# A change to a kernel

A Trainium2 kernel in raw Bass. Each change is traced through the code before it is run; then its result is given, and at the end why.

## The inputs

From the reference program:

~~~python
kernel_name = 'mk_adj_preln_d2_adj_r2_ccf642'
_drawn_inputs = setup_inputs
def setup_inputs(seed: int=0):
    np.random.seed(seed)
    _w = jnp.asarray
    def _rec_inputs():
        import jax
        import jax.numpy as jnp
        _gk = jax.random.key(seed)
        x = -0.0002928 + 1 * jax.random.normal(jax.random.fold_in(_gk, 1), (32, 256, 256), jnp.float32)
        _a = jax.random.bernoulli(jax.random.fold_in(_gk, 2), 0.0078125, (256, 256))
        _a = jnp.logical_or(_a, jnp.swapaxes(_a, -1, -2))
        _a = jnp.logical_or(_a, jnp.eye(256, dtype=bool))
        adj = _a.astype(jnp.int32)
        return (x, adj)
    x, adj = _rec_inputs()
    def _L0_gnn_setup():
        import jax, jax.numpy as jnp
        import numpy as np
        D_MODEL = 256
        NUM_HEADS = 8
        D_HEAD = D_MODEL // NUM_HEADS
        B, N = (4, 1024)
        key = jax.random.key(seed)
        ks = jax.random.split(key, 10)
        s = 1.0 / np.sqrt(D_MODEL)
        inp = {'h': jax.random.normal(ks[0], (B, N, D_MODEL), dtype=jnp.float32), 'adj': jax.random.randint(ks[1], (N, N), 0, 2, dtype=jnp.int32), 'Wq': jax.random.uniform(ks[2], (D_MODEL, D_MODEL), jnp.float32, -s, s), 'bq': jax.random.uniform(ks[3], (D_MODEL,), jnp.float32, -s, s), 'Wk': jax.random.uniform(ks[4], (D_MODEL, D_MODEL), jnp.float32, -s, s), 'bk': jax.random.uniform(ks[5], (D_MODEL,), jnp.float32, -s, s), 'Wv': jax.random.uniform(ks[6], (D_MODEL, D_MODEL), jnp.float32, -s, s), 'bv': jax.random.uniform(ks[7], (D_MODEL,), jnp.float32, -s, s), 'Wo': jax.random.uniform(ks[8], (D_MODEL, D_MODEL), jnp.float32, -s, s), 'bo': jax.random.uniform(ks[9], (D_MODEL,), jnp.float32, -s, s)}
        return inp
    _L0_gnn_all = _L0_gnn_setup()
    _L0_gnn_in = {k: v for k, v in _L0_gnn_all.items() if k in ('Wq', 'bq', 'Wk', 'bk', 'Wv', 'bv', 'Wo', 'bo')}
    del _L0_gnn_all
    def _L1_gnn_setup():
        import jax, jax.numpy as jnp
        import numpy as np
        B, K, DIN, DOUT = (32, 64, 256, 256)
        key = jax.random.key(seed)
        k1, k2, k3, k4 = jax.random.split(key, 4)
        x = jax.random.normal(k1, (B, K, DIN), dtype=jnp.float32)
        adj = jax.random.randint(k2, (K, K), 0, 2, dtype=jnp.int32)
        W = jax.random.normal(k3, (DOUT, 2 * DIN), dtype=jnp.float32) * 0.02
        b = jax.random.normal(k4, (DOUT,), dtype=jnp.float32) * 0.02
        return {'x': x, 'adj': adj, 'W': W, 'b': b}
    _L1_gnn_all = _L1_gnn_setup()
    _L1_gnn_in = {k: v for k, v in _L1_gnn_all.items() if k in ('W', 'b')}
    del _L1_gnn_all
    return {'x': x, 'adj': adj, 'L0_gnn_Wq': _L0_gnn_in['Wq'], 'L0_gnn_bq': _L0_gnn_in['bq'], 'L0_gnn_Wk': _L0_gnn_in['Wk'], 'L0_gnn_bk': _L0_gnn_in['bk'], 'L0_gnn_Wv': _L0_gnn_in['Wv'], 'L0_gnn_bv': _L0_gnn_in['bv'], 'L0_gnn_Wo': _L0_gnn_in['Wo'], 'L0_gnn_bo': _L0_gnn_in['bo'], 'L1_gnn_W': _L1_gnn_in['W'], 'L1_gnn_b': _L1_gnn_in['b']}
def setup_inputs(seed=0):
    import zlib
    import numpy as np
    out = dict(_drawn_inputs(seed))
    spreads = {}
    factors = {'L0_gnn_Wq': 6.068,
     'L0_gnn_bq': 8.0,
     'L0_gnn_Wk': 5.908,
     'L0_gnn_bk': 8.0,
     'L0_gnn_bv': 2.725}
    for name, (base, spread) in spreads.items():
        noise = np.random.default_rng([zlib.crc32(name.encode()), seed]).standard_normal(out[name].shape)
        drawn = base * np.exp(spread * noise) if base else spread * noise
        out[name] = jnp.asarray(drawn.astype(out[name].dtype))
    for name, factor in factors.items():
        out[name] = (out[name] * factor).astype(out[name].dtype)
    return out
~~~

## The kernel

This version passes the check below.

~~~python
from contextlib import ExitStack
import concourse.bass as bass
from concourse import mybir
F32 = mybir.dt.float32
F32R = mybir.dt.float32r
I32 = mybir.dt.int32
ALU = mybir.AluOpType
ACT = mybir.ActivationFunctionType
AX_X = mybir.AxisListType.X
P = 128
LN_EPS = 1e-5
MASKED = 1e30
N_DMA = 16
def graph_layers(nc, x, qk_weights, other_weights, biases, bias_rows, adjacency, ident, out):
    B, N, D = x.shape
    TT = N // P
    FC = D // P
    HD = 32
    H = D // HD
    HC = P // HD
    SCALE = float(HD) ** -0.5
    assert TT == 2 and FC == 2 and N == 256 and D == 256
    x_t = x.rearrange("b (t p) f -> b p t f", p=P)
    out_t = out.rearrange("b (t p) f -> b p t f", p=P)
    with ExitStack() as ctx:
        def sb(name, shape, dt=F32):
            return ctx.enter_context(nc.sbuf_tensor(name, shape, dt))
        def ps(name, shape):
            return ctx.enter_context(nc.psum_tensor(name, shape, F32))
        def sem(name):
            return ctx.enter_context(nc.semaphore(name))
        qk_raw = sb("qk_raw", [P, 2 * FC, D])
        other_raw = sb("other_raw", [P, 4 * FC, D])
        wq_raw, wk_raw = (qk_raw[:, FC * i:FC * i + FC] for i in range(2))
        wv_raw, wo_raw, wi_raw, wj_raw = (other_raw[:, FC * i:FC * i + FC] for i in range(4))
        weights = [sb(f"w_{n}", [P, 2, FC, D], F32R) for n in ("q", "k", "v", "o", "i", "j")]
        wq, wk, wv, wo, wi, wj = weights
        wq_scaled = sb("wq_scaled", [P, FC, D])
        bias_cols = sb("bias_cols", [P, 3 * FC])
        bq_raw, bk_s, bv_s = (bias_cols[:, FC * i:FC * i + FC] for i in range(3))
        bq_s = sb("bq_s", [P, FC])
        bv_rep = sb("bv_rep", [P, FC, P])
        bo_b1_rows = sb("bo_b1_rows", [P, 2 * D])
        bo_rows, b1_rows = (bo_b1_rows[:, D * i:D * i + D] for i in range(2))
        adj_both = sb("adj_both", [P, 2 * TT, N], I32)
        adj_i, adjT_i = (adj_both[:, TT * i:TT * i + TT] for i in range(2))
        adj_f = sb("adj_f", [P, TT, N])
        adjT_r = sb("adjT_r", [P, TT, N], F32R)
        mask = sb("mask", [P, TT, N])
        deg = sb("deg", [P, TT])
        out_bias = sb("out_bias", [P, TT, D])
        deg_bias = sb("deg_bias", [P, TT, D])
        idn = sb("idn", [P, P])
        minus_half = sb("minus_half", [P, TT])
        zeros = sb("zeros", [P, P])
        def two(name, shape, dt=F32):
            return [sb(f"{name}_{i}", shape, dt) for i in range(2)]
        X = two("X", [P, TT, D])
        bn1, mv1 = two("bn1", [P, TT, 6]), two("mv1", [P, TT, 2])
        ve1, rs1 = two("ve1", [P, TT]), two("rs1", [P, TT])
        XN = two("XN", [P, TT, D])
        HT = two("HT", [P, 2, FC, N], F32R)
        Q = sb("Q", [P, 2, FC, N], F32R)
        K = sb("K", [P, 2, FC, N], F32R)
        QS = two("QS", [P, HC, FC, N], F32R)
        KS = two("KS", [P, HC, FC, N], F32R)
        V = two("V", [P, TT, D])
        NSM = 4
        SM = sb("SM", [P, NSM, TT, N])
        PR = sb("PR", [P, NSM, TT, N])
        MN = two("MN", [P, H, TT])
        DEN = two("DEN", [P, H, TT])
        RD = two("RD", [P, H, TT])
        RDX = two("RDX", [P, TT, H, HD])
        PT = sb("PT", [P, H, TT, N])
        RS = sb("RS", [P, FC, N])
        OF = two("OF", [P, FC, N])
        OT = two("OT", [P, 2, FC, N], F32R)
        XB = two("XB", [P, TT, D])
        X1 = two("X1", [P, TT, D])
        X1B = two("X1B", [P, TT, D])
        bn2, mv2 = two("bn2", [P, TT, 6]), two("mv2", [P, TT, 2])
        ve2, rs2 = two("ve2", [P, TT]), two("rs2", [P, TT])
        XN2 = two("XN2", [P, TT, D])
        GT = two("GT", [P, 2, FC, N], F32R)
        MJ = two("MJ", [P, 2, TT, D], F32R)
        MIB = two("MIB", [P, TT, D])
        OUT = two("OUT", [P, TT, D])
        S_ps = [ps(f"S_ps_{i}", [P, TT, N]) for i in range(2)]
        PT_ps = [ps(f"PT_ps_{i}", [P, TT, N]) for i in range(2)]
        O_ps = ps("O_ps", [P, FC, N])
        G_ps = [ps(f"G_ps_{i}", [P, 2, N]) for i in range(3)]
        qk_loaded, adj_loaded, ident_loaded, rest_loaded = (
            sem(n) for n in ("qk_loaded", "adj_loaded", "ident_loaded", "rest_loaded"))
        setup_dve = sem("setup_dve")
        hi_ok, split_ok = sem("hi_ok"), sem("split_ok")
        setup_act = sem("setup_act")
        wo_bv_mm = sem("wo_bv_mm")
        zeros_set = sem("zeros_set")
        setup_pool = sem("setup_pool")
        x_loaded = [sem(f"x_loaded_{i}") for i in range(2)]
        xr_loaded = [sem(f"xr_loaded_{i}") for i in range(2)]
        q_stacked = [sem(f"q_stacked_{i}") for i in range(2)]
        k_stacked = [sem(f"k_stacked_{i}") for i in range(2)]
        stored = [sem(f"stored_{i}") for i in range(2)]
        ht_mm, q_mm, k_mm, v_mm, s_mm, t_mm, o_mm, r_mm, y_mm, gt_mm, mi_mm, mj_mm, a_mm = (
            sem(f"{n}_mm") for n in ("ht", "q", "k", "v", "s", "t", "o", "r", "y", "gt", "mi", "mj", "a"))
        hthi_ok, qhi_ok, khi_ok, v_ok, exp_ok, pt_ok, r_ok, othi_ok, gthi_ok, mjhi_ok = (
            sem(n) for n in ("hthi_ok", "qhi_ok", "khi_ok", "v_ok", "exp_ok", "pt_ok", "r_ok", "othi_ok",
                             "gthi_ok", "mjhi_ok"))
        st1_ok, ht_ok, qlo_ok, klo_ok, min_ok, rd_ok, of_ok, x1_ok, st2_ok, xn2_ok, gt_ok, mj_ok, mib_ok, out_ok = (
            sem(n) for n in ("st1_ok", "ht_ok", "qlo_ok", "klo_ok", "min_ok", "rd_ok", "of_ok", "x1_ok",
                             "st2_ok", "xn2_ok", "gt_ok", "mj_ok", "mib_ok", "out_ok"))
        dve_bn1, dve_mv1, dve_bn2, dve_mv2, dve_rd = (
            sem(n) for n in ("dve_bn1", "dve_mv1", "dve_bn2", "dve_mv2", "dve_rd"))
        dve_passed, pool_passed = sem("dve_passed"), sem("pool_passed")
        rs1_ok, xn1_ok, xb_ok, ot_ok, rs2_ok, x1b_ok = (
            sem(n) for n in ("rs1_ok", "xn1_ok", "xb_ok", "ot_ok", "rs2_ok", "x1b_ok"))
        SETUP_DVE = 9
        SETUP_POOL = 3
        WARM_UP = 24
        N_STACK = 3
        AHEAD, BEHIND = 3, 3
        def wait(eng, s, value):
            if isinstance(value, int) and value <= 0:
                return
            eng.wait_ge(s, value)
        def stand_alone(eng, passed):
            eng.sem_inc(passed, 1)
        def pipeline(eng, step):
            def at_number(g):
                return lambda k: (g + k, (g + k) // 2, (g + k) % 2) if 0 <= g + k < B else None
            def at_register(i, base):
                return lambda k: (2 * i + (base + k), i + (base + k) // 2, (base + k) % 2)
            first = 5
            pairs = (B - AHEAD - first) // 2
            for g in range(-AHEAD, first):
                step(at_number(g))
            with eng.Fori(0, pairs) as i:
                step(at_register(i, first))
                step(at_register(i, first + 1))
            for g in range(first + 2 * pairs, B + BEHIND):
                step(at_number(g))
        def run(task, graph, *args):
            if graph is not None:
                task(*graph, *args)
        def is_first(n):
            return isinstance(n, int) and n == 0
        def is_early(n):
            return isinstance(n, int) and n < 2
        block = ctx.enter_context(nc.Block())
        @block.sync
        def _(sp):
            def load_x(n, half, p, early=False):
                if is_early(n) and not early:
                    return
                wait(sp, xn1_ok, n - 1)
                sp.dma_start(X[p][:], x_t[n]).then_inc(x_loaded[p], N_DMA)
            load_x(0, 0, 0, early=True)
            sp.dma_start(qk_raw[:], qk_weights.rearrange("(c p) o -> p c o", p=P)).then_inc(qk_loaded, N_DMA)
            sp.dma_start(bias_cols[:], biases).then_inc(qk_loaded, N_DMA)
            load_x(1, 0, 1, early=True)
            sp.dma_start(idn[:], ident).then_inc(ident_loaded, N_DMA)
            sp.dma_start(adj_both[:], adjacency.rearrange("(t p) n -> p t n", p=P)).then_inc(adj_loaded, N_DMA)
            sp.dma_start(other_raw[:], other_weights.rearrange("(c p) o -> p c o", p=P)
                         ).then_inc(rest_loaded, N_DMA)
            sp.dma_start(bo_b1_rows[:], bias_rows.rearrange("(a f) -> a f", a=1).to_broadcast([P, 2 * D])
                         ).then_inc(rest_loaded, N_DMA)
            def load_residual(n, half, p):
                wait(sp, x1_ok, n - 1)
                sp.dma_start(XB[p][:], x_t[n]).then_inc(xr_loaded[p], N_DMA)
            def stack(p, stacks, parts, order, stacked):
                for row, part in enumerate(order):
                    sp.dma_start(stacks[p][HD * row:HD * row + HD].rearrange("p a c n -> p (a c n)").bitcast(F32),
                                 parts[:, part].rearrange("p c n -> p (c n)").bitcast(F32)
                                 ).then_inc(stacked[p], N_DMA)
            def stack_q(n, half, p):
                wait(sp, s_mm, H * (n - 1))
                sp.wait_ge(qhi_ok, n + 1)
                sp.wait_ge(qlo_ok, n + 1)
                stack(p, QS, Q, (0, 1, 0), q_stacked)
            def stack_k(n, half, p):
                wait(sp, s_mm, H * (n - 1))
                sp.wait_ge(khi_ok, n + 1)
                sp.wait_ge(klo_ok, n + 1)
                stack(p, KS, K, (0, 0, 1), k_stacked)
            def store(n, half, p):
                sp.wait_ge(out_ok, n + 1)
                sp.dma_start(out_t[n], OUT[p][:]).then_inc(stored[p], N_DMA)
            def step(at):
                run(store, at(-3))
                run(load_x, at(+3))
                run(stack_q, at(+1))
                run(load_residual, at(0))
                run(stack_k, at(+1))
            pipeline(sp, step)
            for i in range(2):
                sp.wait_ge(stored[i], N_DMA * (B // 2))
        @block.gpsimd
        def _(pool):
            pool.memset(minus_half[:], -0.5).then_inc(setup_pool, 1)
            for n, stack in enumerate((KS[0], QS[1])):
                pool.wait_ge(setup_pool, n + 1)
                pool.memset(stack[3 * HD:].bitcast(F32), 0.0).then_inc(setup_pool, 1)
            pool.wait_ge(setup_pool, SETUP_POOL)
            def norm_1(n, half, p):
                pool.wait_ge(st1_ok, n + 1)
                pool.tensor_tensor(rs1[p][:], ve1[p][:], minus_half[:], ALU.pow).then_inc(rs1_ok, 1)
                pool.wait_ge(rs1_ok, n + 1)
                wait(pool, ht_mm, n - 1)
                stand_alone(pool, pool_passed)
                for t in range(TT):
                    last = pool.tensor_scalar(XN[p][:, t], X[p][:, t], mv1[p][:, t, 0:1], rs1[p][:, t:t + 1],
                                              ALU.subtract, ALU.mult)
                last.then_inc(xn1_ok, 1)
            def add_out_bias(n, half, p):
                if is_first(n):
                    pool.wait_ge(setup_dve, SETUP_DVE)
                pool.wait_ge(xr_loaded[p], N_DMA * (half + 1))
                pool.tensor_tensor(XB[p][:], XB[p][:], out_bias[:], ALU.add).then_inc(xb_ok, 1)
            def attended_lo(n, half, p):
                pool.wait_ge(othi_ok, n + 1)
                pool.tensor_tensor(OT[p][:, 1], OF[p][:], OT[p][:, 0].bitcast(F32), ALU.subtract
                                   ).then_inc(ot_ok, 1)
            def rsqrt_2(n, half, p):
                pool.wait_ge(st2_ok, n + 1)
                pool.tensor_tensor(rs2[p][:], ve2[p][:], minus_half[:], ALU.pow).then_inc(rs2_ok, 1)
            def add_deg_bias(n, half, p):
                pool.wait_ge(x1_ok, n + 1)
                wait(pool, mib_ok, n - 1)
                pool.tensor_tensor(X1B[p][:], X1[p][:], deg_bias[:], ALU.add).then_inc(x1b_ok, 1)
            def step(at):
                run(rsqrt_2, at(-2))
                run(add_deg_bias, at(-2))
                run(add_out_bias, at(-1))
                run(norm_1, at(+2))
                run(attended_lo, at(-1))
            pipeline(pool, step)
        @block.scalar
        def _(act):
            act.wait_ge(setup_pool, 2)
            act.activation(KS[1][3 * HD:], KS[0][3 * HD:].bitcast(F32), ACT.Copy).then_inc(setup_act, 1)
            act.wait_ge(qk_loaded, N_DMA * 2)
            act.activation(wk[:, 0], wk_raw, ACT.Copy).then_inc(hi_ok, 1)
            act.wait_ge(setup_dve, 3)
            act.activation(wq[:, 0], wq_scaled[:], ACT.Copy).then_inc(hi_ok, 1)
            def other_weights_hi():
                act.wait_ge(rest_loaded, N_DMA * 2)
                for w, raw in ((wv, wv_raw), (wo, wo_raw), (wi, wi_raw), (wj, wj_raw)):
                    act.activation(w[:, 0], raw, ACT.Copy).then_inc(hi_ok, 1)
            def exps(n, half, p, h):
                act.wait_ge(min_ok, H * n + h + 1)
                wait(act, t_mm, H * n + h + 1 - NSM)
                if h == 0:
                    wait(act, rd_ok, n - 1)
                for t in range(TT):
                    last = act.activation(PR[:, h % NSM, t], SM[:, h % NSM, t], ACT.Exp, scale=-1.0,
                                          bias=MN[p][:, h, t:t + 1], accum_out=DEN[p][:, h, t:t + 1])
                last.then_inc(exp_ok, 1)
            def copy_probs(n, half, p, h):
                if h % HC == 0:
                    wait(act, o_mm, FC * (n - 1) + h // HC + 1)
                act.wait_ge(t_mm, H * n + h + 1)
                act.activation(PT[:, h], PT_ps[h % 2][:], ACT.Copy).then_inc(pt_ok, 1)
            def input_hi(n, half, p):
                act.wait_ge(ht_mm, n + 1)
                wait(act, v_mm, n - 1)
                act.activation(HT[p][:, 0], G_ps[2][:], ACT.Relu).then_inc(hthi_ok, 1)
                if is_first(n):
                    other_weights_hi()
            def q_hi(n, half, p):
                act.wait_ge(q_mm, n + 1)
                wait(act, q_stacked[1 - p], N_DMA * N_STACK * (half + p))
                for c in range(FC):
                    last = act.activation(Q[:, 0, c], G_ps[1][:, c], ACT.Identity, bias=bq_s[:, c:c + 1])
                last.then_inc(qhi_ok, 1)
            def k_hi(n, half, p):
                act.wait_ge(k_mm, n + 1)
                wait(act, k_stacked[1 - p], N_DMA * N_STACK * (half + p))
                for c in range(FC):
                    last = act.activation(K[:, 0, c], G_ps[0][:, c], ACT.Identity, bias=bk_s[:, c:c + 1])
                last.then_inc(khi_ok, 1)
            def copy_v(n, half, p):
                act.wait_ge(v_mm, n + 1)
                wait(act, o_mm, FC * (n - 1))
                act.activation(V[p][:], G_ps[0][:], ACT.Copy).then_inc(v_ok, 1)
            def copy_denominators(n, half, p):
                act.wait_ge(r_mm, n + 1)
                wait(act, of_ok, n)
                act.activation(RS[:], G_ps[0][:], ACT.Copy).then_inc(r_ok, 1)
            def attended_hi(n, half, p):
                act.wait_ge(of_ok, n + 1)
                wait(act, y_mm, n - 1)
                act.activation(OT[p][:, 0], OF[p][:], ACT.Copy).then_inc(othi_ok, 1)
            def hidden_hi(n, half, p):
                act.wait_ge(gt_mm, n + 1)
                wait(act, mi_mm, n - 1)
                act.activation(GT[p][:, 0], G_ps[2][:], ACT.Relu).then_inc(gthi_ok, 1)
            def neighbours_hi(n, half, p):
                act.wait_ge(mj_mm, n + 1)
                wait(act, a_mm, n - 1)
                act.activation(MJ[p][:, 0], G_ps[2][:], ACT.Copy).then_inc(mjhi_ok, 1)
            def step(at):
                run(exps, at(0), 2)
                run(copy_denominators, at(-1))
                run(q_hi, at(+1))
                run(copy_probs, at(0), 0)
                run(attended_hi, at(-1))
                run(copy_probs, at(0), 1)
                run(k_hi, at(+1))
                run(exps, at(0), 3)
                run(neighbours_hi, at(-2))
                run(exps, at(0), 4)
                run(copy_probs, at(0), 2)
                run(exps, at(0), 5)
                run(input_hi, at(+2))
                run(copy_probs, at(0), 3)
                run(exps, at(0), 6)
                run(copy_v, at(+1))
                run(copy_probs, at(0), 4)
                run(exps, at(0), 7)
                run(copy_probs, at(0), 5)
                run(exps, at(+1), 0)
                run(copy_probs, at(0), 6)
                run(copy_probs, at(0), 7)
                run(exps, at(+1), 1)
                run(hidden_hi, at(-1))
            pipeline(act, step)
        @block.vector
        def _(dve):
            def row_minima(n, half, p, h):
                dve.wait_ge(s_mm, H * n + h + 1)
                wait(dve, exp_ok, H * n + h + 1 - NSM)
                stand_alone(dve, dve_passed)
                for t in range(TT):
                    last = dve.tensor_tensor_reduce(
                        out=SM[:, h % NSM, t], in0=S_ps[h % 2][:, t], in1=mask[:, t], scale=1.0, scalar=3e38,
                        op0=ALU.add, op1=ALU.min, accum_out=MN[p][:, h, t:t + 1])
                last.then_inc(min_ok, 1)
            def relu_lo(dst, src, ok):
                dve.scalar_tensor_tensor(out=dst[:, 1], in0=src[:], scalar=0.0, in1=dst[:, 0].bitcast(F32),
                                         op0=ALU.max, op1=ALU.subtract).then_inc(ok, 1)
            def biased_lo(dst, src, bias, ok):
                for c in range(FC):
                    last = dve.scalar_tensor_tensor(out=dst[:, 1, c], in0=src[:, c], scalar=bias[:, c:c + 1],
                                                    in1=dst[:, 0, c].bitcast(F32), op0=ALU.add, op1=ALU.subtract)
                last.then_inc(ok, 1)
            def statistics(n, p, src, bn, mv, ve, bn_sem, mv_sem, ok):
                for t in range(TT):
                    last = dve.bn_stats(bn[p][:, t], src[p][:, t])
                last.then_inc(bn_sem, 1)
                dve.wait_ge(bn_sem, n + 1)
                stand_alone(dve, dve_passed)
                for t in range(TT):
                    last = dve.bn_aggr(mv[p][:, t], bn[p][:, t])
                last.then_inc(mv_sem, 1)
                dve.wait_ge(mv_sem, n + 1)
                dve.tensor_scalar(ve[p][:], mv[p][:, :, 1], LN_EPS, None, ALU.add).then_inc(ok, 1)
            def statistics_1(n, half, p, early=False):
                if is_early(n) and not early:
                    return
                dve.wait_ge(x_loaded[p], N_DMA * (half + 1))
                wait(dve, xn1_ok, n - 1)
                statistics(n, p, X, bn1, mv1, ve1, dve_bn1, dve_mv1, st1_ok)
            dve.memset(zeros[:], 0.0).then_inc(zeros_set, 1)
            dve.memset(QS[0][3 * HD:].bitcast(F32), 0.0).then_inc(setup_dve, 1)
            statistics_1(0, 0, 0, early=True)
            dve.wait_ge(qk_loaded, N_DMA * 2)
            dve.tensor_scalar(bq_s[:], bq_raw, -SCALE, None, ALU.mult).then_inc(setup_dve, 1)
            dve.tensor_scalar(wq_scaled[:], wq_raw, -SCALE, None, ALU.mult).then_inc(setup_dve, 1)
            for c in range(FC):
                last = dve.tensor_copy(bv_rep[:, c], bv_s[:, c:c + 1].to_broadcast([P, P]))
            last.then_inc(setup_dve, 1)
            dve.wait_ge(hi_ok, 1)
            dve.tensor_tensor(wk[:, 1], wk_raw, wk[:, 0].bitcast(F32), ALU.subtract).then_inc(split_ok, 1)
            dve.wait_ge(hi_ok, 2)
            dve.wait_ge(setup_dve, 3)
            dve.tensor_tensor(wq[:, 1], wq_scaled[:], wq[:, 0].bitcast(F32), ALU.subtract).then_inc(split_ok, 1)
            statistics_1(1, 0, 1, early=True)
            dve.wait_ge(adj_loaded, N_DMA)
            dve.tensor_copy(adj_f[:], adj_i).then_inc(setup_dve, 1)
            dve.tensor_copy(adjT_r[:], adjT_i).then_inc(setup_dve, 1)
            dve.wait_ge(setup_dve, 5)
            dve.tensor_scalar(mask[:], adj_f[:], 0.0, MASKED, ALU.is_equal, ALU.mult).then_inc(setup_dve, 1)
            dve.tensor_reduce(deg[:], adj_f[:], AX_X, ALU.add).then_inc(setup_dve, 1)
            def other_weights_lo():
                for n, (w, raw) in enumerate(((wv, wv_raw), (wo, wo_raw), (wi, wi_raw), (wj, wj_raw))):
                    dve.wait_ge(hi_ok, n + 3)
                    dve.tensor_tensor(w[:, 1], raw, w[:, 0].bitcast(F32), ALU.subtract).then_inc(split_ok, 1)
                dve.wait_ge(rest_loaded, N_DMA * 2)
                dve.wait_ge(setup_dve, 8)
                for t in range(TT):
                    dve.tensor_scalar(deg_bias[:, t], b1_rows, deg[:, t:t + 1], None, ALU.mult)
                dve.wait_ge(wo_bv_mm, 1)
                for t in range(TT):
                    last = dve.tensor_tensor(out_bias[:, t], O_ps[:, 0], bo_rows, ALU.add)
                last.then_inc(setup_dve, 1)
                dve.wait_ge(setup_dve, SETUP_DVE)
            def input_lo(n, half, p):
                dve.wait_ge(hthi_ok, n + 1)
                relu_lo(HT[p], G_ps[2], ht_ok)
                if isinstance(n, int) and n == 1:
                    other_weights_lo()
            def q_lo(n, half, p):
                dve.wait_ge(qhi_ok, n + 1)
                biased_lo(Q, G_ps[1], bq_s, qlo_ok)
            def k_lo(n, half, p):
                dve.wait_ge(khi_ok, n + 1)
                biased_lo(K, G_ps[0], bk_s, klo_ok)
            def denominators(n, half, p):
                dve.wait_ge(exp_ok, H * (n + 1))
                dve.reciprocal(RD[p][:], DEN[p][:]).then_inc(dve_rd, 1)
                dve.wait_ge(dve_rd, n + 1)
                wait(dve, r_mm, n - 1)
                for t in range(TT):
                    last = dve.tensor_copy(RDX[p][:, t], RD[p][:, :, t:t + 1].to_broadcast([P, H, HD]))
                last.then_inc(rd_ok, 1)
            def normalise(n, half, p):
                dve.wait_ge(r_ok, n + 1)
                dve.wait_ge(o_mm, FC * (n + 1))
                wait(dve, ot_ok, n - 1)
                dve.tensor_tensor(OF[p][:], O_ps[:], RS[:], ALU.mult).then_inc(of_ok, 1)
            def add_input(n, half, p):
                dve.wait_ge(y_mm, n + 1)
                dve.wait_ge(xb_ok, n + 1)
                wait(dve, x1b_ok, n - 1)
                dve.tensor_tensor(X1[p][:], G_ps[1][:], XB[p][:], ALU.add).then_inc(x1_ok, 1)
            def statistics_2(n, half, p):
                dve.wait_ge(x1_ok, n + 1)
                statistics(n, p, X1, bn2, mv2, ve2, dve_bn2, dve_mv2, st2_ok)
            def norm_2(n, half, p):
                dve.wait_ge(rs2_ok, n + 1)
                wait(dve, gt_mm, n - 1)
                for t in range(TT):
                    last = dve.tensor_scalar(XN2[p][:, t], X1[p][:, t], mv2[p][:, t, 0:1], rs2[p][:, t:t + 1],
                                             ALU.subtract, ALU.mult)
                last.then_inc(xn2_ok, 1)
            def hidden_lo(n, half, p):
                dve.wait_ge(gthi_ok, n + 1)
                relu_lo(GT[p], G_ps[2], gt_ok)
            def neighbours_lo(n, half, p):
                dve.wait_ge(mjhi_ok, n + 1)
                dve.tensor_tensor(MJ[p][:, 1], G_ps[2][:], MJ[p][:, 0].bitcast(F32), ALU.subtract
                                  ).then_inc(mj_ok, 1)
            def add_own(n, half, p):
                dve.wait_ge(mi_mm, n + 1)
                dve.wait_ge(x1b_ok, n + 1)
                for t in range(TT):
                    last = dve.scalar_tensor_tensor(out=MIB[p][:, t], in0=G_ps[1][:, t], scalar=deg[:, t:t + 1],
                                                    in1=X1B[p][:, t], op0=ALU.mult, op1=ALU.add)
                last.then_inc(mib_ok, 1)
            def add_aggregate(n, half, p):
                dve.wait_ge(mib_ok, n + 1)
                dve.wait_ge(a_mm, n + 1)
                wait(dve, stored[p], N_DMA * half)
                dve.tensor_tensor(OUT[p][:], G_ps[0][:], MIB[p][:], ALU.add).then_inc(out_ok, 1)
            def step(at):
                run(statistics_1, at(+2))
                run(row_minima, at(0), 2)
                run(row_minima, at(0), 3)
                run(hidden_lo, at(-2))
                run(row_minima, at(0), 4)
                run(normalise, at(-1))
                run(q_lo, at(+1))
                run(row_minima, at(0), 5)
                run(k_lo, at(+1))
                run(row_minima, at(0), 6)
                run(neighbours_lo, at(-2))
                run(add_input, at(-1))
                run(statistics_2, at(-1))
                run(input_lo, at(+2))
                run(row_minima, at(0), 7)
                run(norm_2, at(-1))
                run(add_own, at(-2))
                run(row_minima, at(+1), 0)
                run(row_minima, at(+1), 1)
                run(add_aggregate, at(-2))
                run(denominators, at(0))
            pipeline(dve, step)
        @block.tensor
        def _(pe):
            pe.wait_ge(zeros_set, 1)
            for _ in range(WARM_UP):
                pe.matmul(O_ps[:, 1, :P], zeros[:], zeros[:], start=True, stop=True)
            pe.wait_ge(ident_loaded, N_DMA)
            HI, LO = 0, 1
            PASSES = ((HI, HI), (HI, LO), (LO, HI))
            def by_feature(dst, w, src, mm):
                for c in range(FC):
                    for n, (k, u, v) in enumerate((k, u, v) for k in range(FC) for u, v in PASSES):
                        last = pe.matmul(dst[:, c], w[:, u, k, P * c:P * c + P], src[:, v, k],
                                         start=(n == 0), stop=(n == FC * len(PASSES) - 1))
                last.then_inc(mm, 1)
            def by_token(dst, src, w, mm):
                for t in range(TT):
                    for n, (k, u, v) in enumerate((k, u, v) for k in range(FC) for u, v in PASSES):
                        last = pe.matmul(dst[:, t], src[:, u, k, P * t:P * t + P], w[:, v, k],
                                         start=(n == 0), stop=(n == FC * len(PASSES) - 1))
                last.then_inc(mm, 1)
            def turn(dst, src, mm):
                for c in range(FC):
                    for t in range(TT):
                        last = pe.transpose(dst[:, c, P * t:P * t + P], src[:, t, P * c:P * c + P], idn[:])
                last.then_inc(mm, 1)
            def bank_read(n, *readers):
                for s, away in readers if isinstance(n, int) else readers[:1]:
                    value = n + away + 1
                    wait(pe, s, min(value, B) if isinstance(n, int) else value)
            def project_v_bias():
                pe.wait_ge(rest_loaded, N_DMA * 2)
                pe.wait_ge(setup_dve, 4)
                for c in range(FC):
                    last = pe.matmul(O_ps[:, 0], bv_rep[:, c], wo_raw[:, c], start=(c == 0), stop=(c == FC - 1))
                last.then_inc(wo_bv_mm, 1)
            def turn_input(n, half, p):
                pe.wait_ge(xn1_ok, n + 1)
                bank_read(n, (mj_ok, -4), (gt_ok, -4), (ht_ok, -1))
                turn(G_ps[2], XN[p], ht_mm)
            def project_q(n, half, p):
                if is_first(n):
                    pe.wait_ge(split_ok, 2)
                pe.wait_ge(ht_ok, n + 1)
                bank_read(n, (mib_ok, -4), (x1_ok, -3), (qlo_ok, -1))
                by_feature(G_ps[1], wq, HT[p], q_mm)
            def project_k(n, half, p):
                if is_first(n):
                    pe.wait_ge(split_ok, 1)
                pe.wait_ge(ht_ok, n + 1)
                bank_read(n, (r_ok, -2), (out_ok, -4), (v_ok, -1), (klo_ok, -1))
                by_feature(G_ps[0], wk, HT[p], k_mm)
            def project_v(n, half, p):
                if is_first(n):
                    project_v_bias()
                    pe.wait_ge(split_ok, 3)
                pe.wait_ge(ht_ok, n + 1)
                bank_read(n, (klo_ok, 0), (r_ok, -2), (out_ok, -4), (v_ok, -1))
                by_token(G_ps[0], HT[p], wv, v_mm)
            def scores(n, half, p, h):
                if is_first(n) and h == 0:
                    pe.wait_ge(setup_dve, SETUP_DVE)
                    pe.wait_ge(setup_pool, SETUP_POOL)
                    pe.wait_ge(setup_act, 1)
                if h == 0:
                    pe.wait_ge(q_stacked[p], N_DMA * N_STACK * (half + 1))
                    pe.wait_ge(k_stacked[p], N_DMA * N_STACK * (half + 1))
                wait(pe, min_ok, H * n + h - 1)
                a, c = h % HC, h // HC
                for t in range(TT):
                    last = pe.matmul(S_ps[h % 2][:, t], QS[p][:, a, c, P * t:P * t + P], KS[p][:, a, c],
                                     start=True, stop=True)
                last.then_inc(s_mm, 1)
            def turn_probs(n, half, p, h):
                pe.wait_ge(exp_ok, H * n + h + 1)
                wait(pe, pt_ok, H * n + h - 1)
                for k in range(TT):
                    for t in range(TT):
                        last = pe.transpose(PT_ps[h % 2][:, k, P * t:P * t + P],
                                            PR[:, h % NSM, t, P * k:P * k + P], idn[:])
                last.then_inc(t_mm, 1)
            def weigh(n, half, p, c):
                pe.wait_ge(pt_ok, H * n + HC * (c + 1))
                if c == 0:
                    pe.wait_ge(v_ok, n + 1)
                    wait(pe, of_ok, n)
                for k in range(TT):
                    for a in range(HC):
                        h = HC * c + a
                        last = pe.matmul(O_ps[HD * a:HD * a + HD, c], V[p][:, k, HD * h:HD * h + HD], PT[:, h, k],
                                         start=(k == 0), stop=(k == TT - 1))
                last.then_inc(o_mm, 1)
            def turn_denominators(n, half, p):
                pe.wait_ge(rd_ok, n + 1)
                bank_read(n, (out_ok, -2), (v_ok, 1), (klo_ok, 1), (r_ok, -1))
                for c in range(FC):
                    for t in range(TT):
                        last = pe.transpose(G_ps[0][:, c, P * t:P * t + P], RDX[p][:, t, HC * c:HC * c + HC], idn[:])
                last.then_inc(r_mm, 1)
            def project_out(n, half, p):
                pe.wait_ge(ot_ok, n + 1)
                bank_read(n, (qlo_ok, 2), (mib_ok, -2), (x1_ok, -1))
                by_token(G_ps[1], OT[p], wo, y_mm)
            def turn_hidden(n, half, p):
                pe.wait_ge(xn2_ok, n + 1)
                bank_read(n, (ht_ok, 3), (mj_ok, -1), (gt_ok, -1))
                turn(G_ps[2], XN2[p], gt_mm)
            def neighbours(n, half, p):
                pe.wait_ge(gt_ok, n + 1)
                bank_read(n, (gt_ok, 0), (ht_ok, 3), (mj_ok, -1))
                by_token(G_ps[2], GT[p], wj, mj_mm)
            def own(n, half, p):
                pe.wait_ge(gt_ok, n + 1)
                bank_read(n, (x1_ok, 1), (qlo_ok, 3), (mib_ok, -1))
                by_token(G_ps[1], GT[p], wi, mi_mm)
            def aggregate(n, half, p):
                pe.wait_ge(mj_ok, n + 1)
                bank_read(n, (v_ok, 3), (klo_ok, 3), (r_ok, 1), (out_ok, -1))
                for t in range(TT):
                    for m, (k, v) in enumerate((k, v) for k in range(TT) for v in (HI, LO)):
                        last = pe.matmul(G_ps[0][:, t], adjT_r[:, k, P * t:P * t + P], MJ[p][:, v, k],
                                         start=(m == 0), stop=(m == 2 * TT - 1))
                last.then_inc(a_mm, 1)
            def step(at):
                run(scores, at(0), 2)
                run(scores, at(0), 3)
                run(turn_probs, at(-1), 6)
                run(turn_probs, at(-1), 7)
                run(weigh, at(-1), 0)
                run(turn_hidden, at(-2))
                run(turn_probs, at(0), 0)
                run(turn_denominators, at(-1))
                run(scores, at(0), 4)
                run(weigh, at(-1), 1)
                run(scores, at(0), 5)
                run(turn_probs, at(0), 1)
                run(project_k, at(+1))
                run(neighbours, at(-2))
                run(scores, at(0), 6)
                run(turn_probs, at(0), 2)
                run(scores, at(0), 7)
                run(project_out, at(-1))
                run(turn_input, at(+2))
                run(turn_probs, at(0), 3)
                run(turn_probs, at(0), 4)
                run(project_v, at(+1))
                run(own, at(-2))
                run(scores, at(+1), 0)
                run(aggregate, at(-2))
                run(turn_probs, at(0), 5)
                run(scores, at(+1), 1)
                run(project_q, at(+2))
            pipeline(pe, step)
def kernel(x, adj, L0_gnn_Wq, L0_gnn_bq, L0_gnn_Wk, L0_gnn_bk, L0_gnn_Wv, L0_gnn_bv, L0_gnn_Wo, L0_gnn_bo,
           L1_gnn_W, L1_gnn_b):
    import numpy as np
    import concourse.bacc as bacc
    from concourse.bass_utils import run_bass_kernel_spmd
    def laid(a):
        return np.ascontiguousarray(np.asarray(a))
    D = x.shape[2]
    W1 = np.asarray(L1_gnn_W)
    def by_partition(b):
        return laid(np.asarray(b).reshape(D // P, P).T)
    def dims_first(w):
        w = np.asarray(w)
        return laid(w.reshape(D // P, P // 32, 32, -1).transpose(0, 2, 1, 3).reshape(w.shape))
    arrays = {
        "x": laid(x),
        "qk_weights": laid(np.concatenate([dims_first(L0_gnn_Wq).T, dims_first(L0_gnn_Wk).T])),
        "other_weights": laid(np.concatenate([np.asarray(L0_gnn_Wv).T, np.asarray(L0_gnn_Wo).T,
                                              W1[:, :D].T, W1[:, D:].T])),
        "biases": laid(np.concatenate([by_partition(b) for b in (dims_first(L0_gnn_bq), dims_first(L0_gnn_bk),
                                                                 L0_gnn_bv)], axis=1)),
        "bias_rows": laid(np.concatenate([np.asarray(L0_gnn_bo), np.asarray(L1_gnn_b)])),
        "adjacency": laid(np.concatenate([np.asarray(adj), np.asarray(adj).T])),
        "ident": np.eye(P, dtype=np.float32),
    }
    nc = bacc.Bacc("TRN2", target_bir_lowering=False, num_devices=1)
    args = [nc.dram_tensor(f"in_{n}", a.shape, mybir.dt.from_np(a.dtype), kind="ExternalInput").ap()
            for n, a in arrays.items()]
    out = nc.dram_tensor("out", x.shape, F32, kind="ExternalOutput").ap()
    graph_layers(nc, *args, out)
    r = run_bass_kernel_spmd(nc, [{f"in_{n}": a for n, a in arrays.items()}], core_ids=[0])
    return r.results[0]["out"]
~~~

## The check

Each version is built for the chip and then run in the instruction-level simulator with its race detector on. The run must end, and the outputs must be finite and agree with the reference within bounds. A version can fail by a data race, a semaphore race, a deadlock, NaN or inf, wrong values, a read of memory that it has not written, or a refusal by the build. The simulator fills memory that was never written with NaN and refuses most reads of bytes that still belong to an earlier tile.

## Change 1, to the kernel above

~~~diff
--- before.py
+++ after.py
@@ -191,8 +191,8 @@
                 run(store, at(-3))
                 run(load_x, at(+3))
                 run(stack_q, at(+1))
+                run(stack_k, at(+1))
                 run(load_residual, at(0))
-                run(stack_k, at(+1))
             pipeline(sp, step)
             for i in range(2):
                 sp.wait_ge(stored[i], N_DMA * (B // 2))
@@ -301,13 +301,13 @@
                 wait(act, a_mm, n - 1)
                 act.activation(MJ[p][:, 0], G_ps[2][:], ACT.Copy).then_inc(mjhi_ok, 1)
             def step(at):
+                run(q_hi, at(+1))
                 run(exps, at(0), 2)
+                run(k_hi, at(+1))
                 run(copy_denominators, at(-1))
-                run(q_hi, at(+1))
                 run(copy_probs, at(0), 0)
                 run(attended_hi, at(-1))
                 run(copy_probs, at(0), 1)
-                run(k_hi, at(+1))
                 run(exps, at(0), 3)
                 run(neighbours_hi, at(-2))
                 run(exps, at(0), 4)
@@ -457,13 +457,13 @@
             def step(at):
                 run(statistics_1, at(+2))
                 run(row_minima, at(0), 2)
+                run(q_lo, at(+1))
                 run(row_minima, at(0), 3)
+                run(k_lo, at(+1))
                 run(hidden_lo, at(-2))
                 run(row_minima, at(0), 4)
                 run(normalise, at(-1))
-                run(q_lo, at(+1))
                 run(row_minima, at(0), 5)
-                run(k_lo, at(+1))
                 run(row_minima, at(0), 6)
                 run(neighbours_lo, at(-2))
                 run(add_input, at(-1))
@@ -526,14 +526,14 @@
                 if is_first(n):
                     pe.wait_ge(split_ok, 1)
                 pe.wait_ge(ht_ok, n + 1)
-                bank_read(n, (r_ok, -2), (out_ok, -4), (v_ok, -1), (klo_ok, -1))
+                bank_read(n, (out_ok, -4), (v_ok, -1), (r_ok, -3), (klo_ok, -1))
                 by_feature(G_ps[0], wk, HT[p], k_mm)
             def project_v(n, half, p):
                 if is_first(n):
                     project_v_bias()
                     pe.wait_ge(split_ok, 3)
                 pe.wait_ge(ht_ok, n + 1)
-                bank_read(n, (klo_ok, 0), (r_ok, -2), (out_ok, -4), (v_ok, -1))
+                bank_read(n, (r_ok, -2), (klo_ok, 0), (out_ok, -4), (v_ok, -1))
                 by_token(G_ps[0], HT[p], wv, v_mm)
             def scores(n, half, p, h):
                 if is_first(n) and h == 0:
@@ -570,7 +570,7 @@
                 last.then_inc(o_mm, 1)
             def turn_denominators(n, half, p):
                 pe.wait_ge(rd_ok, n + 1)
-                bank_read(n, (out_ok, -2), (v_ok, 1), (klo_ok, 1), (r_ok, -1))
+                bank_read(n, (klo_ok, 2), (out_ok, -2), (v_ok, 1), (r_ok, -1))
                 for c in range(FC):
                     for t in range(TT):
                         last = pe.transpose(G_ps[0][:, c, P * t:P * t + P], RDX[p][:, t, HC * c:HC * c + HC], idn[:])
@@ -593,7 +593,7 @@
                 by_token(G_ps[1], GT[p], wi, mi_mm)
             def aggregate(n, half, p):
                 pe.wait_ge(mj_ok, n + 1)
-                bank_read(n, (v_ok, 3), (klo_ok, 3), (r_ok, 1), (out_ok, -1))
+                bank_read(n, (v_ok, 3), (r_ok, 1), (klo_ok, 3), (out_ok, -1))
                 for t in range(TT):
                     for m, (k, v) in enumerate((k, v) for k in range(TT) for v in (HI, LO)):
                         last = pe.matmul(G_ps[0][:, t], adjT_r[:, k, P * t:P * t + P], MJ[p][:, v, k],
@@ -601,6 +601,7 @@
                 last.then_inc(a_mm, 1)
             def step(at):
                 run(scores, at(0), 2)
+                run(project_k, at(+1))
                 run(scores, at(0), 3)
                 run(turn_probs, at(-1), 6)
                 run(turn_probs, at(-1), 7)
@@ -612,7 +613,6 @@
                 run(weigh, at(-1), 1)
                 run(scores, at(0), 5)
                 run(turn_probs, at(0), 1)
-                run(project_k, at(+1))
                 run(neighbours, at(-2))
                 run(scores, at(0), 6)
                 run(turn_probs, at(0), 2)
~~~

### Trace

1. The diff in order.
 - Sync `step`: `stack_k` (reads `K`, writes `KS[p]`) moves ahead of `load_residual` (`XB[p]`).
 - Scalar `step`: `q_hi(g+1)` becomes first, and `k_hi(g+1)` follows `exps(g,2)`, ahead of `copy_denominators(g-1)`.
 - Vector `step`: `q_lo(g+1)` follows minima 2, and `k_lo(g+1)` follows minima 3.
 - `project_k`, `project_v`, `turn_denominators`, `aggregate`: `bank_read` lists for `G_ps[0]` change.
 - Tensor `step`: `project_k(g+1)` moves to just after `scores(g,2)`.

2. The order on bank `G_ps[0]` in step g is now project_k(g+1), turn_denominators(g-1), project_v(g+1), aggregate(g-2). In the register loop (g = 5..28) `readers[:1]` keeps only the first reader, so each first entry must name the directly preceding user.
 - project_k, n=g+1: the preceding user is aggregate(g-3), which is n-4; `(out_ok, -4)` fits.
 - turn_denominators, n=g-1: preceded by project_k(g+1), which is n+2; `(klo_ok, 2)` fits.
 - project_v, n=g+1: preceded by the transpose of g-1, which is n-2; `(r_ok, -2)` fits.
 - aggregate, n=g-2: preceded by project_v(g+1), which is n+3; `(v_ok, 3)` fits.
 At g=10 the values are out_ok 8, klo_ok 12, r_ok 10, v_ok 12. `k_lo` itself waits `khi_ok`, so klo_ok covers both the ScalarE and VectorE reads. The single waits form a complete chain.

3. Do the numbered steps leave a hole? At g=0, turn_denominators(-1) is absent, but project_v(1) also waits klo_ok 2. At g=-1, project_v(0) waits klo_ok 1. At g=1, project_k(2) waits v_ok 2 and klo_ok 2. At the tail, g=31: no projection; turn_denominators(30) has out_ok 29, covering aggregate(28) of step 30. Aggregate(29) has r_ok 31, covering graph 30, and v_ok capped at 32. At g=32, turn_denominators(31) waits out_ok 30, covering aggregate(29). Closed.

4. Can the early klo wait deadlock? turn_denominators(g-1) needs k_lo(g+1). VectorE first runs statistics_1(g+2), minima(g,2), q_lo(g+1), minima(g,3). Scores 2 and 3 and project_k are already issued ahead on TensorE. ScalarE must finish the tail of step g-1: `copy_probs(g-1,6)`, `7`, exps(g,1), `hidden_hi(g-2)`. Those need turn_probs(g-1,6/7) and turn_hidden(g-2), and all three precede turn_denominators on TensorE. Then q_hi(g+1) has q_mm from step g-1, exps(g,2) needs min_ok 8g+3 and t_mm 8g-1, and k_hi has k_mm. No edge returns to turn_denominators.

5. project_k(g+1) now stands ahead of turn_probs(g-1,6), on which the ScalarE tail depends. It needs ht_ok g+2 (input_lo(g+1), step g-1) and out_ok g-2 (add_aggregate(g-3), step g-1). That VectorE work follows minima(g,1), whose exp_ok 8g-2 is graph g-1 head 5, issued before the ScalarE tail. The numbered v_ok g+1 and r_ok g-1 also come from ScalarE step g-1 ahead of that tail. No cycle.

6. VectorE order: k_lo precedes `normalise(g-1)`, which waits r_ok g; that needs turn_denominators, released by k_lo. minima(g,4) needs scores(g,4), placed after turn_denominators, also behind k_lo on VectorE. The direction is consistent.

7. Is `Q` or `K` overwritten early? `q_hi` waits `q_stacked[1 - p]` at 48*(half+p): n=10 gives 240, five stacks of odd graphs, graph 9 included. `stack_q` waited both qhi_ok and qlo_ok, so the old low-part read is over too. K has the same guard. `KS[p]` for n waits s_mm 8(n-1), covering graph n-2. Each of these semaphores gets its next group only after the scores of the earlier graph of that parity, so a count of 48 cannot mix groups.

8. Sync queue: load_residual(g) now waits behind klo_ok g+2. Its consumer `add_out_bias(g)` is in step g+1, and k_lo(g+1) needs nothing from it. load_x(g+3) stays ahead of the stacks. `XB[p]` is guarded by x1_ok g-1.

9. `HT[p]`: input_hi(n+2) waits v_mm n+1, and the projections of n all come no later than project_v(n) in TensorE order; the Trainium skill states that matmuls complete in program order. `G_ps[1]`: the order project_out, own, project_q is unchanged, with `(qlo_ok, 2)` still guarding project_out.

10. Startup, g=-1: project_k(0) needs split_ok 1 and ht_ok 1, both supplied earlier. turn_input(1) still precedes project_v(0), whose bias matmul releases other_weights_lo. q_hi(0) reads `bq_s` after ScalarE's setup_dve 3 wait. No new operand, shape or allocation appears, so the build has nothing new to refuse.

11. The riskiest new access is the transpose of denominators writing `G_ps[0]` soon after project_k; `bank_read(n, (klo_ok, 2), ...)` closes it. No fault was found, so a pass is forecast.

Verdict before the run: it passes the check (chance of passing: 94 in 100).

### Result

The version passed the check. It also gave the right result on a Trainium2 chip.

## Why change 1 passed

A near version deadlocked:

~~~text
DeadlockException: Deadlock detected!
simulate(): machine quiescent with 14 timeline(s) still parked — deadlock:
  Core 0: ACT waits for PE, PE waits for ACT.
  The program has branches, so an instruction said to be still to come may never run.
  Core 0: ACT is stuck at I-562 (Activation, kernel.py:264): t_mm (Sem126) is 6 and must be >= 7. PE I-2675 (Matmult, kernel.py:557) would add 1, but comes 19 instructions after I-2654, where PE is stuck; 73 more instructions would add to it.
  Core 0: PE is stuck at I-2654 (EventSemaphore, just before kernel.py:491): r_ok (Sem140) is 0 and mu
~~~

From that version to this one:

~~~diff
--- before.py
+++ after.py
@@ -527,5 +527,5 @@
                     pe.wait_ge(split_ok, 1)
                 pe.wait_ge(ht_ok, n + 1)
-                bank_read(n, (out_ok, -4), (v_ok, -1), (r_ok, -2), (klo_ok, -1))
+                bank_read(n, (out_ok, -4), (v_ok, -1), (r_ok, -3), (klo_ok, -1))
                 by_feature(G_ps[0], wk, HT[p], k_mm)
             def project_v(n, half, p):
~~~

The easiest place to break is `project_k(g+1)`, now ahead of `turn_denominators(g-1)` on the in-order TensorE queue. In numbered steps `bank_read` waits on every reader. The near version's `(r_ok, -2)` asks graph n = g+1 for r_ok g. The increment to g comes from `copy_denominators(g-1)`, which needs the transpose that now stands behind the wait.

The wait first has a positive value at g = 1: `project_k(2)` wants r_ok 1. The message shows PE stuck with r_ok 0. ACT is stuck at t_mm 6 needing 7, which is `copy_probs(0, 6)` at the end of step 0; its `turn_probs(0, 6)` also sits behind `project_k(2)`. The graph and head are recounted from the code; the message gives only the counts.

`(r_ok, -3)` asks for g-1, whose transpose was issued in step g-1. In the unchanged kernel `(r_ok, -2)` was safe because `turn_denominators` preceded `project_k`.

Bank `G_ps[0]` stays ordered in the register loop, where only `readers[:1]` is waited on: out_ok -4, klo_ok +2, r_ok -2, v_ok +3 each name the directly preceding user. The deciding rule comes from the code: a queue must not wait for an increment that depends on its own later instruction. The message confirms it.

The trace in hindsight. The forecast was right. Step 5 decided it: it tested the new place of `project_k(g+1)` and found that "r_ok g-1" comes from ScalarE step g-1. Recounted, n = g+1 with offset -3 gives g-1, one less than the near version's g. Steps 2 and 3 gave the other half, the ordering on `G_ps[0]`; at g = 10 the waits 8, 12, 10 and 12 recount correctly. One sentence of step 5 is too wide: only `add_aggregate(g-3)` follows minima(g,1) in VectorE step g-1, while `input_lo(g+1)` comes before it. The step's conclusion stands, because the earlier place only makes ht_ok g+2 available sooner. Step 5 did not say that an offset of -2 would hang. The result settles for the simulated run the deadlock doubts of steps 4 to 6 and 8; the chip run adds a right result there.

To carry over. When an instruction moves earlier on an in-order queue and keeps a list of bank waits, recompute each offset against the new order: naming the nearest earlier user is enough, and it must never name one now issued behind the wait. Check the numbered steps, which wait on the whole list, apart from the register loop, which waits on the first entry only.
